# A change to a kernel

A Trainium2 kernel in Tile. Each change is traced through the code before it is run; then its result is given, and at the end why.

## The inputs

The reference program's inputs, by name, type and shape:

~~~text
x: float32 [128, 64, 512]
adj: float32 [64, 64]
L0_gnn_Wq: float32 [512, 512]
L0_gnn_bq: float32 [512]
L0_gnn_Wk: float32 [512, 512]
L0_gnn_bk: float32 [512]
L0_gnn_Wv: float32 [512, 512]
L0_gnn_bv: float32 [512]
L1_gnn_Wq: float32 [512, 512]
L1_gnn_bq: float32 [512]
L1_gnn_Wk: float32 [512, 512]
L1_gnn_bk: float32 [512]
L1_gnn_Wv: float32 [512, 512]
L1_gnn_bv: float32 [512]
L1_gnn_Wo: float32 [512, 512]
L1_gnn_bo: float32 [512]
L2_gnn_Wq: float32 [512, 512]
L2_gnn_Wk: float32 [512, 512]
L2_gnn_Wv: float32 [512, 512]
L3_gnn_w_qkv: float32 [512, 1536]
L3_gnn_w_proj: float32 [512, 512]
L3_gnn_b_proj: float32 [512]
L3_gnn_ln_gamma: float32 [512]
L3_gnn_ln_beta: float32 [512]
~~~

## The kernel

This version passes the check below.

~~~python
from contextlib import ExitStack
import heapq
import numpy as np
import concourse.bass as bass
import concourse.tile as tile
from concourse import mybir
from concourse.bass import ts
from concourse.masks import make_identity
from concourse._compat import with_exitstack
F32 = mybir.dt.float32
U16 = mybir.dt.uint16
AF = mybir.ActivationFunctionType
ALU = mybir.AluOpType
AX = mybir.AxisListType
P = 128
G = 64
D = 512
KC = D // P
HD = 64
NT = 4
T = NT * P
H2 = T // 2
LN_EPS = 1e-5
NEG = -1.0e9
MASKED = -1.0e30
QS = HD ** -0.5
W11, W21, W22, WT1, WT2, WT3, WT4 = range(7)
BLOCKS = {1: W11, 2: W21, 3: W22, 4: WT4, 5: WT1, 6: WT2, 7: WT3}
ORDER = (1, 6, 5, 2, 7, 3, 4)
class Engine:
    def __init__(self, plan, name):
        self.plan, self.name = plan, name
    def __getattr__(self, op):
        return lambda *a, **k: self.plan.record(self.name, op, a, k)
class Plan:
    def __init__(self, nc):
        self.nc = nc
        self.steps, self.products = [], []
        self.wrote, self.readers, self.known = {}, {}, {}
        self.group = None
        for e in ("tensor", "vector", "scalar", "gpsimd", "sync"):
            setattr(self, e, Engine(self, e))
    def grains(self, ap):
        key = (ap.tensor.name, ap.offset, ap.ap, ap.dtype)
        if key not in self.known:
            size = 2 if ap.dtype == U16 else 4
            space, dims = str(ap.space).upper(), [(st * size, n) for st, n in ap.ap]
            off = ap.offset * size
            if bass.MemoryType.DRAM in space or "HBM" in space:
                unit, halves = 1024, [0]
            else:
                (row, n), dims = dims[0], dims[1:]
                row = row or 4
                p0, off = divmod(off, row)
                halves = sorted({p0 // G, (p0 + n - 1) // G})
                unit = 4 * D if bass.MemoryType.PSUM in space else (4 if row < 4 * G else 4 * G)
            at = np.array([off])
            for st, n in dims:
                if st and n > 1:
                    k = np.arange(n) if st >= unit else np.unique(np.append(np.arange(0, n, max(1, unit // st)), n - 1))
                    at = np.unique((at[:, None] + k[None, :] * st))
            self.known[key] = [(key[0], h, int(g)) for g in np.unique(at // unit) for h in halves]
        return self.known[key]
    def record(self, eng, op, a, k):
        aps = [v for v in list(a) + list(k.values()) if isinstance(v, bass.AP)]
        reads = {g for v in aps[1:] for g in self.grains(v)}
        writes = set(self.grains(aps[0]))
        step = (eng, [(op, a, k)], reads, writes, *duration(eng, op, aps, a, k))
        if self.group is None:
            self.add(*step)
        elif self.group == []:
            self.group[:] = step
        else:
            g = self.group
            assert g[0] == eng
            g[1].extend(step[1])
            g[2].update(reads)
            g[3].update(writes)
            g[4] += step[4]
            g[5] = max(g[5], step[5])
    def begin(self):
        self.group = []
    def end(self, extra=0):
        g, self.group = self.group, None
        self.add(g[0], g[1], g[2], g[3], g[4] + extra, g[5])
    def add(self, eng, calls, reads, writes, busy, late):
        i = len(self.steps)
        deps = {self.wrote[g] for g in reads | writes if g in self.wrote}
        for g in writes:
            deps |= self.readers.pop(g, set())
            self.wrote[g] = i
        for g in reads:
            self.readers.setdefault(g, set()).add(i)
        deps.discard(i)
        if eng == "tensor":
            self.products.append(i)
        elif eng == "sync" and len(self.products) >= AHEAD:
            deps.add(self.products[-AHEAD])
        self.steps.append((eng, calls, deps, busy, late))
    def order(self):
        n = len(self.steps)
        wait = [len(s[2]) for s in self.steps]
        users = [[] for _ in range(n)]
        for i, s in enumerate(self.steps):
            for d in s[2]:
                users[d].append(i)
        rank = [i - RUSH * any(v.tensor.name.startswith("mm_") for c in s[1] for v in c[1][1:] if isinstance(v, bass.AP)) for i, s in enumerate(self.steps)]
        ready = [0.0] * n
        free = {e: 0.0 for e in ("tensor", "vector", "scalar", "gpsimd", "sync")}
        moved = 0.0
        port = 0.0
        soon = {e: [] for e in free}
        here = {e: [] for e in free}
        for i in range(n):
            if not wait[i]:
                heapq.heappush(soon[self.steps[i][0]], (0.0, rank[i], i))
        out = []
        while len(out) < n:
            best = None
            for e in free:
                while soon[e] and soon[e][0][0] <= free[e]:
                    heapq.heappush(here[e], heapq.heappop(soon[e])[1:])
                if here[e]:
                    at = free[e]
                elif soon[e]:
                    at = soon[e][0][0]
                else:
                    continue
                if best is None or at < best[0]:
                    best = (at, e)
            at, e = best
            if not here[e]:
                while soon[e] and soon[e][0][0] <= at:
                    heapq.heappush(here[e], heapq.heappop(soon[e])[1:])
            i = heapq.heappop(here[e])[1]
            eng, _, _, busy, late = self.steps[i]
            if e == "sync":
                moved = max(moved, at + 1400) + late / 180
                late = moved + 600 - at - busy
            elif e == "vector" and late == PORT:
                busy += max(0.0, free["gpsimd"] - at)
                port = at + busy
            elif e == "gpsimd":
                busy += max(0.0, port - at)
            free[e] = at + busy
            out.append((at, i))
            for u in users[i]:
                same = self.steps[u][0] == e
                ready[u] = max(ready[u], at + busy + (0.0 if same and e != "sync" else late))
                wait[u] -= 1
                if not wait[u]:
                    heapq.heappush(soon[self.steps[u][0]], (ready[u], rank[u], u))
        self.start = {i: at for at, i in out}
        self.span = max(free.values())
        return [i for _, i in sorted(out)]
    def issue(self):
        for i in self.order():
            eng, calls = self.steps[i][:2]
            for op, a, k in calls:
                getattr(getattr(self.nc, eng), op)(*a, **k)
class Ring:
    def __init__(self, pool, bufs):
        self.pool, self.bufs, self.tags = pool, bufs, {}
    def tile(self, shape, dtype, tag, name):
        size = int(np.prod(shape[1:]))
        have, used = self.tags.setdefault(tag, ([], [0]))
        i = used[0] % self.bufs
        used[0] += 1
        if i == len(have):
            have.append(self.pool.tile([shape[0], max(size, 8)], dtype, tag=f"{tag}_{i}", name=f"{tag}_{i}"))
        t = have[i]
        assert t.shape[1] >= size
        dims = "abcde"[: len(shape) - 1]
        if len(dims) == 1:
            return t[:, :size]
        return t[:, :size].rearrange(
            f"p ({' '.join(dims)}) -> p {' '.join(dims)}", **{d: k for d, k in zip(dims, shape[1:])}
        )
PORT = 150.5
RUSH = 60
AHEAD = 16
def duration(eng, op, aps, a, k):
    out = aps[0]
    n = out.free_size()
    if eng == "tensor":
        kdim, m = aps[1].partition_size(), aps[1].free_size()
        if op == "transpose":
            return 109, 200
        pass_ = max(n, P if m > HD else HD) * 0.842
        if m <= HD:
            pass_ = pass_ / (2 if kdim > HD else 4) + 1
        return 2 * pass_, 200
    if eng == "vector":
        n = max([n] + [v.free_size() for v in aps[1:]])
        if op == "bn_stats":
            return 590, 150
        if n <= HD:
            return 120, 150
        if out.dtype == U16:
            return 0.67 * n, PORT
        fixed = {"scalar_tensor_tensor": 140, "tensor_reduce": 100}.get(op, 85)
        two = sum(bass.MemoryType.PSUM not in str(v.space) and v.free_size() > HD for v in aps[1:]) > 1
        return fixed + n * 1.01, PORT if two else 150
    if eng == "scalar":
        own = isinstance(k.get("scale"), bass.AP)
        return max(240 + 0.49 * n, (1.32 if out.dtype == U16 else 1.4 if own else 0.95) * n), 170
    if eng == "gpsimd":
        if n <= HD:
            return (1010 if ALU.pow in a else 310), 120
        return n * (1.82 if n > D else 2.41), 120
    size = (2 if out.dtype == U16 else 4) * n * out.partition_size()
    return 1270 if k.get("transpose") else 520, size
@with_exitstack
def gnn_stack_kernel(
    ctx: ExitStack,
    tc: tile.TileContext,
    x, adj,
    wq0, bq0, wk0, bk0, wv0, bv0,
    wq1, bq1, wk1, bk1, wv1, bv1, wo1, bo1,
    wq2, wk2, wv2,
    wqkv3, wp3, bp3, gam3, bet3,
    out,
):
    nc = tc.nc
    ctx.enter_context(tc.manual_schedule())
    plan = Plan(nc)
    pe, dve, act, gps = plan.tensor, plan.vector, plan.scalar, plan.gpsimd
    NB = x.shape[0] * x.shape[1] // T
    xr = x.rearrange("b n d -> (b n) d").rearrange("(k t p) d -> k t p d", t=NT, p=P)
    outr = out.rearrange("b n d -> (b n) d").rearrange("(k t p) d -> k t p d", t=NT, p=P)
    def pool(name, bufs, **kw):
        return Ring(ctx.enter_context(tc.tile_pool(name=name, bufs=1, **kw)), bufs)
    const, wp, p1, p2, p4, p8, p3 = (
        pool("const", 1), pool("w", 4), pool("p1", 1), pool("p2", 2), pool("p4", 4), pool("p8", 8), pool("p3", 3),
    )
    rows = pool("rows", 3)
    sm = pool("sm", 4)
    dram = ctx.enter_context(tc.tile_pool(name="dram", bufs=1, space=bass.MemoryType.DRAM))
    ps_mm = pool("ps_mm", 3, space=bass.MemoryType.PSUM)
    ps_so = pool("ps_so", 2, space=bass.MemoryType.PSUM)
    ps_t = pool("ps_t", 1, space=bass.MemoryType.PSUM)
    ident = const.tile([P, P], F32, tag="ident", name="ident")
    make_identity(nc, ident)
    ones = const.tile([P, 1], F32, tag="ones", name="ones")
    gps.memset(ones, 1.0)
    mhalf = const.tile([P, 2 * NT], F32, tag="mhalf", name="mhalf")
    gps.memset(mhalf, -0.5)
    def dma(dst, src):
        plan.sync.dma_start(dst, src)
    def col(name, src):
        t = const.tile([P, KC], F32, tag=name, name=name)
        dma(t, src.rearrange("(c p) -> p c", p=P))
        return t
    def row_bc(name, src):
        t = rows.tile([P, D], F32, tag="row", name=name)
        dma(t, src.partition_broadcast(P))
        return t
    state = [
        [dram.tile([NT, P, D], F32, tag=f"x{l}_{k}", name=f"x{l}_{k}") for k in range(NB)]
        for l in range(3)
    ]
    def source(l, k):
        return xr[k] if l == 0 else state[l - 1][k]
    def target(l, k):
        return outr[k] if l == 3 else state[l][k]
    xins = {}
    def load_x(n):
        l, k = divmod(n, NB)
        xins[n] = []
        for t in range(NT):
            xt = p4.tile([P, D], F32, tag="xin", name=f"xin_{n}_{t}")
            dma(xt, source(l, k)[t])
            xins[n].append(xt)
    load_x(0)
    def load_w(name, src):
        w = wp.tile([P, 7, 2, H2], F32, tag="w", name=name)
        b12 = p2.tile([P, 2, H2], F32, tag="b12", name=f"b12_{name}")
        def part(i, j):
            return src[i * H2 : (i + 1) * H2, j * H2 : (j + 1) * H2].rearrange("(c p) f -> p c f", p=P)
        dma(w[:, W11], part(0, 0))
        dma(b12, part(0, 1))
        dma(w[:, W22], part(1, 1))
        dma(w[:, W21], part(1, 0))
        return w, b12
    def sums_w(w, b12, eng):
        tt = eng.tensor_tensor
        tt(w[:, WT1], b12, w[:, W11], ALU.subtract)
        tt(w[:, WT2], w[:, W22], w[:, WT1], ALU.subtract)
        yield 1
        tt(w[:, WT4], w[:, W21], w[:, WT2], ALU.subtract)
        tt(w[:, WT3], w[:, W22], b12, ALU.subtract)
    W = {}
    def weight(name, src, eng=gps):
        got = load_w(name, src)
        W[name] = got[0]
        yield 4
        yield from sums_w(*got, eng)
    def now(gen):
        for _ in gen:
            pass
    first = [load_w("q0", wq0)]
    adj2 = const.tile([P, G], F32, tag="adj2", name="adj2")
    for h in range(2):
        dma(adj2[h * G : (h + 1) * G, :], adj)
    bqc0, bkc0 = col("bq0", bq0), col("bk0", bk0)
    first += [load_w("k0", wk0)]
    bqc1, bkc1, bvc1 = col("bq1", bq1), col("bk1", bk1), col("bv1", bv1)
    mask0, mask1, mask3 = (const.tile([P, G], F32, tag=f"mask{l}", name=f"mask{l}") for l in (0, 1, 3))
    def make_masks():
        dve.tensor_scalar(mask0, adj2, 0.0, NEG / QS, ALU.is_equal, ALU.mult)
        dve.tensor_scalar(mask1, adj2, -1.0, 1.0, ALU.mult, ALU.add)
        dve.tensor_scalar(mask1, mask1, NEG / QS, None, ALU.mult)
        dve.tensor_scalar(mask3, adj2, 0.0, MASKED, ALU.is_equal, ALU.mult)
    R = {"b0": row_bc("b0", bv0)}
    xo_row = {0: "b0", 1: "b1", 3: "bet"}
    a2d = dram.tile([D, D], F32, tag="a2d", name="a2d")
    v2d = dram.tile([D, D], F32, tag="v2d", name="v2d")
    def raw(tag, src, nm):
        t = p1.tile([P, KC, D], F32, tag=tag, name=nm)
        dma(t, src.rearrange("(c p) f -> p c f", p=P))
        return t
    def fold():
        rq, rk = raw("oT", wq2, "rq"), raw("SO", wk2, "rk")
        yield 8
        for dc in range(KC):
            pa = ps_t.tile([P, D], F32, tag="t", name=f"pfa_{dc}")
            plan.begin()
            for ec in range(KC):
                pe.matmul(pa, rq[:, ec, ts(dc, P)], rk[:, ec, :], start=(ec == 0), stop=(ec == KC - 1))
            plan.end()
            f = p2.tile([P, D], F32, tag="z", name=f"fa_{dc}")
            act.copy(f, pa)
            yield 1
            dma(a2d[dc * P : (dc + 1) * P, :], f)
            yield 1
        rv, ro = raw("oT", wv2, "rv"), raw("SO", wo1, "ro")
        yield 8
        for dc in range(KC):
            pt = ps_t.tile([P, D], F32, tag="t", name=f"pft_{dc}")
            plan.begin()
            for ec in range(KC):
                pe.transpose(pt[:, ts(ec, P)], rv[:, ec, ts(dc, P)], ident)
            plan.end()
            f = p2.tile([P, D], F32, tag="z", name=f"ft_{dc}")
            act.copy(f, pt)
            yield 1
            dma(v2d[dc * P : (dc + 1) * P, :], f)
            yield 1
        bvm = p2.tile([P, KC, P], F32, tag="z", name="bvm")
        dve.tensor_copy(bvm, bvc1.unsqueeze(2).to_broadcast([P, KC, P]))
        pb = ps_t.tile([P, D], F32, tag="t", name="pb")
        plan.begin()
        for ec in range(KC):
            pe.matmul(pb, bvm[:, ec, :], ro[:, ec, :], start=(ec == 0), stop=(ec == KC - 1))
        plan.end()
        b1 = row_bc("b1", bo1)
        dve.tensor_tensor(b1, pb, b1, ALU.add)
        R["b1"] = b1
    def pow_mhalf(dst, src, eps, nm):
        n = dst.shape[1]
        t = sm.tile([P, n], F32, tag="ve", name=f"ve_{nm}")
        gps.tensor_scalar(t, src, eps, None, ALU.add)
        gps.tensor_tensor(dst, t, mhalf[:, :n], ALU.pow)
    def stats(mv, t, src, nm):
        st = sm.tile([P, 6], F32, tag="st", name=f"st_{nm}_{t}")
        dve.bn_stats(st, src)
        dve.bn_aggr(mv[:, t, :], st)
    def halves(t):
        return [t[:, 2 * j : 2 * j + 2, i * H2 : (i + 1) * H2] for i in range(2) for j in range(2)]
    hTs, Ss = {}, {}
    ready = set()
    def turn(dst, src, nm):
        zp = p4.tile([P, 2, D], U16, tag="zp", name=f"zp_{nm}")
        dve.tensor_copy(zp, src.bitcast(U16).rearrange("p (f w) -> p w f", w=2))
        hp = p3.tile([P, 2, KC, P], U16, tag="hp", name=f"hp_{nm}")
        plan.sync.dma_start(
            hp.rearrange("p w c t -> p (w c) t"), zp.rearrange("p w f -> p (w f)"), transpose=True
        )
        act.copy(dst.bitcast(U16).rearrange("p c (t w) -> p w c t", w=2), hp)
    def layer_norm(n):
        mv = sm.tile([P, NT, 2], F32, tag="mv", name=f"mv_{n}")
        rs = sm.tile([P, NT], F32, tag="rs", name=f"rs_{n}")
        nb = sm.tile([P, NT], F32, tag="nb", name=f"nb_{n}")
        def scales(at):
            pow_mhalf(rs[:, at], mv[:, at, 1], LN_EPS, f"{n}")
            dve.scalar_tensor_tensor(nb[:, at], mv[:, at, 0], -1.0, rs[:, at], ALU.mult, ALU.mult)
        for t in range(NT):
            stats(mv, t, xins[n][t], f"{n}")
            if n == 0:
                scales(slice(t, t + 1))
            if t % 2:
                yield 1
        if n:
            scales(slice(0, NT))
        yield 2
        hT = p2.tile([P, KC, T], F32, tag="hT", name=f"hT_{n}")
        hTs[n] = hT
        if n == 0:
            for t in range(NT):
                z = xins[n][t]
                act.activation(z, z, AF.Relu, bias=nb[:, t : t + 1], scale=rs[:, t : t + 1])
                pt = ps_t.tile([P, KC, P], F32, tag="t", name=f"pz_{n}_{t}")
                plan.begin()
                for c in range(KC):
                    pe.transpose(pt[:, c, :], z[:, ts(c, P)], ident)
                plan.end()
                act.copy(hT[:, :, ts(t, P)], pt)
        for t in range(NT) if n else ():
            z = xins[n][t]
            act.activation(z, z, AF.Relu, bias=nb[:, t : t + 1], scale=rs[:, t : t + 1])
            turn(hT[:, :, ts(t, P)], z, f"{n}_{t}")
            yield 1
        del xins[n]
        ready.add(("h", n))
        sums_of(n)
    def sums_x(tag, src, nm, eng):
        S = (p2 if tag == "S" else p1).tile([P, 4, 2, H2], F32, tag=tag, name=nm)
        x11, x12, x21, x22 = halves(src)
        tt = eng.tensor_tensor
        tt(S[:, 0], x21, x22, ALU.add)
        tt(S[:, 1], S[:, 0], x11, ALU.subtract)
        tt(S[:, 2], x11, x21, ALU.subtract)
        tt(S[:, 3], x12, S[:, 1], ALU.subtract)
        return {1: x11, 2: x12, 3: S[:, 3], 4: x22, 5: S[:, 0], 6: S[:, 1], 7: S[:, 2]}
    def prod_T(ps, w, xop, first):
        for f in range(2):
            for kc in range(2):
                pe.matmul(
                    ps[:, f * H2 : (f + 1) * H2], w[:, kc, ts(f, P)], xop[:, kc, :],
                    start=(first and f == 0 and kc == 0), stop=True, skip_group_check=True,
                )
    def prod_N(ps, w, xop, first):
        for t in range(2):
            for kc in range(2):
                pe.matmul(
                    ps[:, t * H2 : (t + 1) * H2], xop[:, kc, ts(t, P)], w[:, kc, :],
                    start=(first and t == 0 and kc == 0), stop=True, skip_group_check=True,
                )
    def projection(prod, w, xop, nm, emit):
        banks = {}
        tmp = {}
        def bank(i):
            banks[i] = ps_mm.tile([P, D], F32, tag="mm", name=f"pp{i}_{nm}")
            return banks[i]
        def tmp_tile(tag):
            tmp[tag] = p1.tile([P, D], F32, tag=tag, name=f"{tag}_{nm}")
            return tmp[tag]
        X = {1: 1, 2: 1, 6: 6, 7: 6, 5: 5, 3: 5, 4: 4}
        for i in ORDER:
            home = X[i]
            first = home == i
            ps = bank(home) if first else banks[home]
            plan.begin()
            prod(ps, w[:, BLOCKS[i]], xop()[i], first)
            plan.end()
            if i == 1:
                act.copy(tmp_tile("s1"), ps)
            elif i == 2:
                emit("Y11", ps)
            elif i == 6:
                dve.tensor_tensor(tmp_tile("u2"), ps, tmp["s1"], ALU.add)
                emit("u2", tmp["u2"])
            elif i == 5:
                emit("z5", ps, tmp_tile("z5"))
            elif i == 7:
                dve.tensor_tensor(tmp_tile("u3"), ps, tmp["s1"], ALU.add)
                emit("u3", tmp["u3"])
                emit("Y22", tmp["u3"], tmp["z5"])
            elif i == 4:
                emit("Y21", ps, tmp["u3"])
            elif i == 3:
                emit("Y12", ps, tmp["u2"])
            if i != ORDER[-1]:
                yield
    PLACE = {"Y11": (0, 0), "Y12": (0, 1), "Y21": (1, 0), "Y22": (1, 1)}
    def emit_plain(region):
        def emit(what, a, b=None):
            if what in ("u2", "u3"):
                return
            if what == "z5":
                act.copy(b, a)
                return
            dst = region(*PLACE[what])
            av = a.rearrange("p (u v) -> p u v", u=dst.shape[1])
            if what == "Y11":
                act.copy(dst, av)
                return
            bv = b.rearrange("p (u v) -> p u v", u=dst.shape[1])
            eng = gps if what == "Y22" else dve
            eng.tensor_tensor(dst, av, bv, ALU.add)
        return emit
    def emit_bias(region, bias):
        def emit(what, a, b=None):
            if what in ("u2", "u3"):
                return
            if what == "z5":
                for f in range(2):
                    act.activation(b[:, ts(f, H2)], a[:, ts(f, H2)], AF.Identity, bias=bias[:, 2 + f : 3 + f])
                return
            i, j = PLACE[what]
            dst = region(i, j)
            if what == "Y22":
                gps.tensor_tensor(
                    dst, a.rearrange("p (u v) -> p u v", u=2), b.rearrange("p (u v) -> p u v", u=2), ALU.add
                )
                return
            for f in range(2):
                bf = bias[:, 2 * j + f : 2 * j + f + 1]
                if what == "Y11":
                    act.activation(dst[:, f], a[:, ts(f, H2)], AF.Identity, bias=bf)
                else:
                    dve.scalar_tensor_tensor(dst[:, f], a[:, ts(f, H2)], bf, b[:, ts(f, H2)], ALU.add, ALU.add)
        return emit
    def region_T(t):
        return lambda i, j: t[:, 2 * j : 2 * j + 2, i * H2 : (i + 1) * H2]
    def region_N(t):
        return lambda i, j: t[:, 2 * i : 2 * i + 2, j * H2 : (j + 1) * H2]
    QUARTERS = ((0, 0), (1, 1), (0, 1), (1, 0))
    def half(i):
        return slice(i * G, (i + 1) * G)
    MASKS = {0: mask0, 1: mask1, 3: mask3}
    NS = 2 * KC * 2
    def scores(qT, kT, g, nm):
        pss = ps_so.tile([P, 2, 2, KC, G], F32, tag="so", name=f"pss_{nm}")
        for p in range(2):
            for c in range(KC):
                for h, x in QUARTERS:
                    b = h ^ x
                    at = ts(4 * g + 2 * p + b, G)
                    pe.matmul(
                        pss[half(x), b, p, c, :], qT[half(h), c, at], kT[half(h), c, at], start=True, stop=True
                    )
        return pss
    def attend(n, qT, kT, v, done):
        l = n // NB
        plan.begin()
        psss = [scores(qT, kT, g, f"{n}_{g}") for g in range(2)]
        plan.end(300)
        ss = [p2.tile([P, 2 * KC, 2, G], F32, tag="s", name=f"s_{n}_{g}") for g in range(2)]
        yield 1
        for s, pss in zip(ss, psss):
            for b in range(2):
                dve.tensor_tensor(
                    s[:, :, b, :], pss[:, b].rearrange("p q c j -> p (q c) j"),
                    MASKS[l].unsqueeze(1).to_broadcast([P, 2 * KC, G]), ALU.add,
                )
            sf = s.rearrange("p q b j -> p (q b) j")
            mx = sm.tile([P, NS], F32, tag="mx", name=f"mx_{n}")
            dve.tensor_reduce(mx, sf, AX.X, ALU.max)
            gps.tensor_tensor(sf, sf, mx.unsqueeze(2).to_broadcast([P, NS, G]), ALU.subtract)
            yield 2
        yield 1
        for s in ss:
            sf = s.rearrange("p q b j -> p (q b) j")
            act.activation(sf, sf, AF.Exp, scale=QS)
            sr = sm.tile([P, NS], F32, tag="sr", name=f"sr_{n}")
            dve.tensor_reduce(sr, sf, AX.X, ALU.add)
            dve.reciprocal(sr, sr)
            gps.tensor_tensor(sf, sf, sr.unsqueeze(2).to_broadcast([P, NS, G]), ALU.mult)
            yield 2
        yield 1
        aTs = []
        for s in ss:
            aT = p2.tile([P, 2, KC, P], F32, tag="aT", name=f"aT_{n}")
            aTs.append(aT)
            for p in range(2):
                if n < N - 1:
                    turn(aT[:, p], s[:, p * KC : (p + 1) * KC].rearrange("p c b j -> p (c b j)"), f"a_{n}_{p}")
                else:
                    pt = ps_mm.tile([P, KC, P], F32, tag="mm", name=f"pa_{n}_{p}")
                    plan.begin()
                    for c in range(KC):
                        pe.transpose(pt[:, c, :], s[:, p * KC + c].rearrange("p b j -> p (b j)"), ident)
                    plan.end()
                    act.copy(aT[:, p], pt)
                yield 1
        yield 1
        yield from done(aTs, v)
    def pieces(n, xo):
        l, k = divmod(n, NB)
        for g in range(2):
            at = slice(2 * g, 2 * g + 2)
            if l in (1, 3):
                yield xo[:, at, :], lambda d, at=at: d[at].rearrange("t p d -> p t d")
            else:
                yield xo[:, at, 0:H2], lambda d, at=at: d[at, :, 0:H2].rearrange("t p d -> p t d")
                for y in range(2):
                    yield (
                        xo[half(y), at, H2:],
                        lambda d, at=at, y=y: d[at, half(1 - y), H2:].rearrange("t p d -> p t d"),
                    )
    def store(n, xo):
        l, k = divmod(n, NB)
        for sb, dr in pieces(n, xo):
            dma(dr(target(l, k)), sb)
    xos = {}
    def load_xo(n):
        l, k = divmod(n, NB)
        xos[n] = p2.tile([P, NT, D], F32, tag="xo", name=f"xo_{n}")
        for sb, dr in pieces(n, xos[n]):
            dma(sb, dr(source(l, k)))
        yield 4
        if l in xo_row:
            row = R[xo_row[l]]
            for t in range(NT):
                gps.tensor_tensor(xos[n][:, t, :], xos[n][:, t, :], row, ALU.add)
                if t < NT - 1:
                    yield 1
        ready.add(("xo", n))
    def finish0(n):
        def done(aTs, v):
            assert ("xo", n) in ready and ("v", n) in ready
            plan.begin()
            pos = []
            for g, aT in enumerate(aTs):
                po = ps_so.tile([P, 2, 2, H2], F32, tag="so", name=f"po_{n}_{g}")
                pos.append(po)
                for p in range(2):
                    for c2 in range(2):
                        for h in range(2):
                            for b, y in QUARTERS:
                                j = b ^ y
                                f = c2 * P + h * HD
                                pe.matmul(
                                    po[half(y), j, p, f : f + HD], aT[half(b), p, 2 * j + c2, half(h ^ b)],
                                    v[half(b), 2 * g + p, j * H2 + f : j * H2 + f + HD], start=True, stop=True,
                                )
            plan.end(300)
            yield 1
            for g, po in enumerate(pos):
                for j in range(2):
                    xv = xos[n][:, 2 * g : 2 * g + 2, j * H2 : (j + 1) * H2]
                    dve.tensor_tensor(xv, po[:, j], xv, ALU.add)
            yield 1
            store(n, xos[n])
        return done
    oTs, SOs = {}, {}
    def finish13(n):
        def done(aTs, v):
            assert ("v", n) in ready
            oTs[n] = p1.tile([P, KC, T], F32, tag="oT", name=f"oT_{n}")
            plan.begin()
            pos = []
            for g, aT in enumerate(aTs):
                po = ps_so.tile([P, 2, 2, KC, G], F32, tag="so", name=f"po_{n}_{g}")
                pos.append(po)
                for p in range(2):
                    for c in range(KC):
                        for b, h in QUARTERS:
                            f = c * P + h * HD
                            pe.matmul(
                                po[half(h), b, p, c, :], v[half(b), 2 * g + p, f : f + HD],
                                aT[half(b), p, c, half(h ^ b)], start=True, stop=True,
                            )
            plan.end(300)
            yield 1
            o5 = oTs[n].rearrange("p c (t b i) -> p b t c i", b=2, i=G)
            for g, po in enumerate(pos):
                for b in range(2):
                    act.copy(o5[:, b, 2 * g : 2 * g + 2], po[:, b])
            if n < N - 1:
                yield 1
                SOs[n] = sums_x("SO", oTs[n], f"SO_{n}", gps)
        return done
    def emit_out1(n):
        xo = xos[n]
        reg = region_N(xo)
        def emit(what, a, b=None):
            v2 = lambda t: t.rearrange("p (u v) -> p u v", u=2)
            if what == "u2":
                gps.tensor_tensor(reg(0, 1), reg(0, 1), v2(a), ALU.add)
            elif what == "u3":
                gps.tensor_tensor(reg(1, 0), reg(1, 0), v2(a), ALU.add)
            elif what == "z5":
                act.copy(b, a)
            elif what == "Y11":
                dve.tensor_tensor(reg(0, 0), v2(a), reg(0, 0), ALU.add)
            elif what == "Y12":
                dve.tensor_tensor(reg(0, 1), v2(a), reg(0, 1), ALU.add)
            elif what == "Y21":
                dve.tensor_tensor(reg(1, 0), v2(a), reg(1, 0), ALU.add)
            else:
                gps.tensor_tensor(a, a, b, ALU.add)
                gps.tensor_tensor(reg(1, 1), reg(1, 1), v2(a), ALU.add)
        return emit
    def emit_out3(n, o):
        reg = region_N(o)
        bp = R["bp"]
        def bc(j):
            return bp[:, j * H2 : (j + 1) * H2].unsqueeze(1).to_broadcast([P, 2, H2])
        def emit(what, a, b=None):
            v2 = lambda t: t.rearrange("p (u v) -> p u v", u=2)
            if what == "u2":
                gps.tensor_tensor(v2(a), v2(a), bc(1), ALU.add)
            elif what == "u3":
                gps.tensor_tensor(reg(1, 0), v2(a), bc(0), ALU.add)
            elif what == "z5":
                dve.tensor_tensor(v2(b), v2(a), bc(1), ALU.add)
            elif what == "Y11":
                dve.tensor_tensor(reg(0, 0), v2(a), bc(0), ALU.add)
            elif what == "Y12":
                dve.tensor_tensor(reg(0, 1), v2(a), v2(b), ALU.add)
            elif what == "Y21":
                dve.tensor_tensor(reg(1, 0), v2(a), reg(1, 0), ALU.add)
            else:
                gps.tensor_tensor(reg(1, 1), v2(a), v2(b), ALU.add)
        return emit
    def tail1(n):
        yield 2
        store(n, xos[n])
    def tail3(n, o):
        xo = xos[n]
        mv = sm.tile([P, NT, 2], F32, tag="mv", name=f"mvo_{n}")
        rs = sm.tile([P, NT], F32, tag="rs", name=f"rso_{n}")
        yield 1
        for t in range(NT):
            stats(mv, t, o[:, t, :], f"o{n}")
            gps.tensor_tensor(xo[:, t, :], xo[:, t, :], o[:, t, :], ALU.add)
            yield t % 2
        pow_mhalf(rs, mv[:, :, 1], LN_EPS, f"o{n}")
        yield 1
        for t in range(NT):
            a = p2.tile([P, D], F32, tag="z", name=f"a_{n}_{t}")
            dve.scalar_tensor_tensor(a, o[:, t, :], mv[:, t, 0:1], R["gam"], ALU.subtract, ALU.mult)
            dve.scalar_tensor_tensor(xo[:, t, :], a, rs[:, t : t + 1], xo[:, t, :], ALU.mult, ALU.add)
            yield 1
        yield 1
        store(n, xo)
    def relate(n, hT, gT, v):
        prt = ps_so.tile([P, 2, D], F32, tag="so", name=f"pr_{n}")
        pr = prt[:, 0, : NT * G].rearrange("p (t i) -> p t i", t=NT)
        plan.begin()
        for p in range(NT):
            for kc in range(KC):
                for b in range(2):
                    at = ts(2 * p + b, G)
                    pe.matmul(
                        pr[half(b), p, :], hT[:, kc, at], gT[:, kc, at], start=(kc == 0), stop=(kc == KC - 1)
                    )
        plan.end(300)
        yield 1
        rel = p2.tile([P, NT, G], F32, tag="s", name=f"rel_{n}")
        dve.tensor_tensor(rel, pr, adj2.unsqueeze(1).to_broadcast([P, NT, G]), ALU.mult)
        yield 1
        sq = p2.tile([P, NT, G], F32, tag="aT", name=f"sq_{n}")
        act.activation(sq, rel, AF.Square)
        yield 6
        assert ("xo", n) in ready and ("v", n) in ready
        pqs = prt[:, 1, :NT], prt[:, 0, NT * G : NT * G + NT]
        pos = [ps_so.tile([P, 2, 2, H2], F32, tag="so", name=f"pv_{n}_0")]
        def weigh(g, po):
            for p in range(2):
                for b, y in QUARTERS:
                    j = b ^ y
                    pe.matmul(
                        po[half(y), j, p, :], rel[half(b), 2 * g + p, :],
                        v[half(b), 2 * g + p, j * H2 : (j + 1) * H2], start=True, stop=True,
                    )
        plan.begin()
        for p in range(NT):
            for b, y in QUARTERS:
                pe.matmul(
                    pqs[b ^ y][half(y), p : p + 1], sq[half(b), p, :], ones[half(b), :], start=True, stop=True
                )
        weigh(0, pos[0])
        plan.end(300)
        ss = sm.tile([P, 2, NT], F32, tag="ss", name=f"ss_{n}")
        for j in range(2):
            dve.tensor_copy(ss[:, j], pqs[j])
        pos.append(ps_so.tile([P, 2, 2, H2], F32, tag="so", name=f"pv_{n}_1"))
        plan.begin()
        weigh(1, pos[1])
        plan.end()
        rn = sm.tile([P, 2, NT], F32, tag="rn", name=f"rn_{n}")
        gps.tensor_tensor(rn.rearrange("p j t -> p (j t)"), ss.rearrange("p j t -> p (j t)"), mhalf, ALU.pow)
        yield 1
        for t in range(NT):
            for j in range(2):
                xo = xos[n][:, t, j * H2 : (j + 1) * H2]
                dve.scalar_tensor_tensor(xo, pos[t // 2][:, j, t % 2], rn[:, j, t : t + 1], xo, ALU.mult, ALU.add)
            yield t % 2
        store(n, xos[n])
    clock = [0]
    queue = []
    count = [0]
    def spawn(gen, delay=0):
        heapq.heappush(queue, (clock[0] + delay, count[0], gen))
        count[0] += 1
    def tick():
        while queue and queue[0][0] <= clock[0]:
            at, c, gen = heapq.heappop(queue)
            d = next(gen, None)
            if d is not None:
                heapq.heappush(queue, (clock[0] + d, count[0], gen))
                count[0] += 1
        clock[0] += 1
    def run(proj):
        while True:
            tick()
            if next(proj, "end") == "end":
                return
    def sums_of(n):
        assert ("h", n) in ready
        Ss[n] = sums_x("S", hTs[n], f"S_{n}", dve if n == 0 else gps)
    N = 4 * NB
    now(layer_norm(0))
    for name, got in zip(("q0", "k0"), first):
        W[name] = got[0]
        now(sums_w(*got, dve))
    now(weight("v0", wv0))
    make_masks()
    NAMES = {0: "qkv", 1: "qkv", 2: "av", 3: "qkv"}
    SRC = {
        "q1": wq1, "k1": wk1, "v1": wv1, "o1": wo1,
        "a2": a2d, "v2": v2d,
        "q3": wqkv3[:, 0:D], "k3": wqkv3[:, D : 2 * D], "v3": wqkv3[:, 2 * D :],
        "o3": wp3,
    }
    def want(name):
        spawn(weight(name, SRC[name]))
    pending_out = None
    for n in range(N):
        l, k = divmod(n, NB)
        last = k == NB - 1
        xop = lambda n=n: Ss[n]
        if n == 3 * NB // 16:
            spawn(fold(), 2)
        if l == 0 and k == 9 * NB // 16:
            want("q1")
        if l == 2 and k == NB // 2:
            R["bp"], R["gam"], R["bet"] = row_bc("bp", bp3), row_bc("gam", gam3), row_bc("bet", bet3)
        if n + 1 < N:
            load_x(n + 1)
            spawn(layer_norm(n + 1), 5 if l != 2 else 2)
        if l != 2:
            qT = p1.tile([P, KC, T], F32, tag="qT", name=f"qT_{n}")
            q_emit = emit_bias(region_T(qT), (bqc0, bqc1)[l]) if l < 2 else emit_plain(region_T(qT))
            run(projection(prod_T, W[f"q{l}"], xop, f"q_{n}", q_emit))
            if last and l < 2:
                want(("k1", "a2")[l])
            kT = p1.tile([P, KC, T], F32, tag="kT", name=f"kT_{n}")
            k_emit = emit_bias(region_T(kT), (bkc0, bkc1)[l]) if l < 2 else emit_plain(region_T(kT))
            run(projection(prod_T, W[f"k{l}"], xop, f"k_{n}", k_emit))
            if last and l < 2:
                want(("v1", "v2")[l])
            v = p1.tile([P, NT, D], F32, tag="v", name=f"v_{n}")
            done = finish0(n) if l == 0 else finish13(n)
            if l == 0:
                spawn(load_xo(n), 2)
            spawn(attend(n, qT, kT, v, done), 3)
            run(projection(prod_N, W[f"v{l}"], xop, f"v_{n}", emit_plain(region_N(v))))
            ready.add(("v", n))
            if last and l < 2:
                want(("o1", "q3")[l])
        else:
            gT = p1.tile([P, KC, T], F32, tag="qT", name=f"gT_{n}")
            run(projection(prod_T, W["a2"], xop, f"g_{n}", emit_plain(region_T(gT))))
            if last:
                want("v3")
            v = p1.tile([P, NT, D], F32, tag="v", name=f"v_{n}")
            spawn(relate(n, hTs[n], gT, v), 2)
            spawn(load_xo(n), 2)
            run(projection(prod_N, W["v2"], xop, f"v_{n}", emit_plain(region_N(v))))
            ready.add(("v", n))
            if last:
                want("o3")
        if pending_out is not None:
            m = pending_out
            lm = m // NB
            assert ("xo", m) in ready and m in SOs
            sop = lambda m=m: SOs[m]
            if lm == 1:
                run(projection(prod_N, W["o1"], sop, f"o_{m}", emit_out1(m)))
                spawn(tail1(m))
                if m == 2 * NB - 1:
                    want("k3")
            else:
                o = p1.tile([P, NT, D], F32, tag="kT", name=f"o_{m}")
                run(projection(prod_N, W["o3"], sop, f"o_{m}", emit_out3(m, o)))
                spawn(tail3(m, o))
        pending_out = n if l in (1, 3) else None
        if l in (1, 3):
            spawn(load_xo(n), 4)
        if n == N - 4:
            w12 = p2.tile([P, 2, H2], F32, tag="b12", name="w12")
            dma(w12, wp3[0:H2, H2:].rearrange("(c p) f -> p c f", p=P))
    while queue:
        tick()
    m = N - 1
    o3 = p1.tile([P, NT, D], F32, tag="kT", name="o_last")
    mv = sm.tile([P, NT, 2], F32, tag="mv", name="mv_last")
    rs = sm.tile([P, NT], F32, tag="rs", name="rs_last")
    for t in range(NT):
        ps = ps_mm.tile([P, D], F32, tag="mm", name=f"pl_{t}")
        plan.begin()
        for j in range(2):
            for kc in range(KC):
                w = ((W["o3"][:, W11], w12), (W["o3"][:, W21], W["o3"][:, W22]))[kc // 2][j]
                pe.matmul(
                    ps[:, j * H2 : (j + 1) * H2], oTs[m][:, kc, ts(t, P)], w[:, kc % 2, :],
                    start=(j == 0 and kc == 0), stop=True, skip_group_check=True,
                )
        plan.end()
        o, xo = o3[:, t, :], xos[m][:, t, :]
        dve.tensor_tensor(o, ps, R["bp"], ALU.add)
        stats(mv, t, o, "last")
        at = slice(t, t + 1)
        pow_mhalf(rs[:, at], mv[:, at, 1], LN_EPS, f"last{t}")
        gps.tensor_tensor(xo, xo, o, ALU.add)
        a = p2.tile([P, D], F32, tag="z", name=f"a_last_{t}")
        dve.scalar_tensor_tensor(a, o, mv[:, t, 0:1], R["gam"], ALU.subtract, ALU.mult)
        dve.scalar_tensor_tensor(xo, a, rs[:, at], xo, ALU.mult, ALU.add)
        dma(target(3, NB - 1)[t], xo)
    plan.issue()
_INS = [
    "x", "adj",
    "L0_gnn_Wq", "L0_gnn_bq", "L0_gnn_Wk", "L0_gnn_bk", "L0_gnn_Wv", "L0_gnn_bv",
    "L1_gnn_Wq", "L1_gnn_bq", "L1_gnn_Wk", "L1_gnn_bk", "L1_gnn_Wv", "L1_gnn_bv", "L1_gnn_Wo", "L1_gnn_bo",
    "L2_gnn_Wq", "L2_gnn_Wk", "L2_gnn_Wv",
    "L3_gnn_w_qkv", "L3_gnn_w_proj", "L3_gnn_b_proj", "L3_gnn_ln_gamma", "L3_gnn_ln_beta",
]
_OUTS = [((128, 64, 512), "float32")]
def kernel(**inputs):
    import numpy as _np
    import concourse.bacc as _bacc
    import concourse.tile as _tile
    from concourse import mybir as _mybir
    from concourse.bass_utils import run_bass_kernel_spmd as _run
    nc = _bacc.Bacc("TRN2", target_bir_lowering=False, num_devices=1)
    arrays, args = {}, []
    for name in _INS:
        a = _np.ascontiguousarray(inputs[name])
        arrays[f"in_{name}_dram"] = a
        args.append(nc.dram_tensor(f"in_{name}_dram", a.shape, _mybir.dt.from_np(a.dtype), kind="ExternalInput").ap())
    for i, (shape, dtype) in enumerate(_OUTS):
        dt = _mybir.dt.from_np(_np.dtype(dtype))
        args.append(nc.dram_tensor(f"out_{i}_dram", shape, dt, kind="ExternalOutput").ap())
    with _tile.TileContext(nc) as tc:
        gnn_stack_kernel(tc, *args)
    r = _run(nc, [arrays], core_ids=[0])
    got = tuple(r.results[0][f"out_{i}_dram"] for i in range(len(_OUTS)))
    return got[0]
~~~

## The check

Each version is built for the chip and then run in the instruction-level simulator with its race detector on. The run must end, and the outputs must be finite and agree with the reference within bounds. A version can fail by a data race, a semaphore race, a deadlock, NaN or inf, wrong values, a read of memory that it has not written, or a refusal by the build. The simulator fills memory that was never written with NaN and refuses most reads of bytes that still belong to an earlier tile. Tile gives a tile its slot at its first write; tiles of one tag take their slots in the order in which the code first writes them, while other ready work may be reordered; a deadlock over slots is found when the kernel is built. The race detector takes semaphore waits and drains, with what follows from them, as order. Queue order serves between TensorE's matmuls and transposes, except in the row-tile case below; on another engine it does not order a compute instruction's write after an earlier compute instruction's read, whatever the distance. It also counts as data races, when nothing orders them, two engines on one PSUM bank and 32-partition quadrant, reads included; two matmuls from different row tiles of one tiling mode into one bank and quadrant; and two Pool instructions in which different Q7 cores both read or both write the same 16 partitions, the cores being counted from each operand's start partition. A wait on an engine's compute instruction covers its earlier compute instructions. Most reads of SBUF or PSUM bytes last written under another tensor's name are refused, padding included.

## Change 1, to the kernel above

~~~diff
--- before.py
+++ after.py
@@ -333,29 +333,14 @@
             yield 1
             dma(a2d[dc * P : (dc + 1) * P, :], f)
             yield 1
-        rv, ro = raw("oT", wv2, "rv"), raw("SO", wo1, "ro")
+        rv = raw("oT", wv2, "rv")
         yield 8
-        for dc in range(KC):
-            pt = ps_t.tile([P, D], F32, tag="t", name=f"pft_{dc}")
-            plan.begin()
-            for ec in range(KC):
-                pe.transpose(pt[:, ts(ec, P)], rv[:, ec, ts(dc, P)], ident)
-            plan.end()
-            f = p2.tile([P, D], F32, tag="z", name=f"ft_{dc}")
-            act.copy(f, pt)
+        for ec in range(KC):
+            f = p2.tile([P, KC, P], F32, tag="z", name=f"ft_{ec}")
+            turn(f, rv[:, ec, :], f"v2_{ec}")
             yield 1
-            dma(v2d[dc * P : (dc + 1) * P, :], f)
+            dma(v2d.rearrange("(c p) e -> p c e", p=P)[:, :, ts(ec, P)], f)
             yield 1
-        bvm = p2.tile([P, KC, P], F32, tag="z", name="bvm")
-        dve.tensor_copy(bvm, bvc1.unsqueeze(2).to_broadcast([P, KC, P]))
-        pb = ps_t.tile([P, D], F32, tag="t", name="pb")
-        plan.begin()
-        for ec in range(KC):
-            pe.matmul(pb, bvm[:, ec, :], ro[:, ec, :], start=(ec == 0), stop=(ec == KC - 1))
-        plan.end()
-        b1 = row_bc("b1", bo1)
-        dve.tensor_tensor(b1, pb, b1, ALU.add)
-        R["b1"] = b1
     def pow_mhalf(dst, src, eps, nm):
         n = dst.shape[1]
         t = sm.tile([P, n], F32, tag="ve", name=f"ve_{nm}")
@@ -367,7 +352,7 @@
         dve.bn_aggr(mv[:, t, :], st)
     def halves(t):
         return [t[:, 2 * j : 2 * j + 2, i * H2 : (i + 1) * H2] for i in range(2) for j in range(2)]
-    hTs, Ss = {}, {}
+    hTs, Ss, vs = {}, {}, {}
     ready = set()
     def turn(dst, src, nm):
         zp = p4.tile([P, 2, D], U16, tag="zp", name=f"zp_{nm}")
@@ -399,12 +384,12 @@
             for t in range(NT):
                 z = xins[n][t]
                 act.activation(z, z, AF.Relu, bias=nb[:, t : t + 1], scale=rs[:, t : t + 1])
-                pt = ps_t.tile([P, KC, P], F32, tag="t", name=f"pz_{n}_{t}")
+                pt = ps_mm.tile([P, KC, P], F32, tag="mm", name=f"pz_{n}_{t}")
                 plan.begin()
                 for c in range(KC):
                     pe.transpose(pt[:, c, :], z[:, ts(c, P)], ident)
                 plan.end()
-                act.copy(hT[:, :, ts(t, P)], pt)
+                (dve.tensor_copy if t else act.copy)(hT[:, :, ts(t, P)], pt)
         for t in range(NT) if n else ():
             z = xins[n][t]
             act.activation(z, z, AF.Relu, bias=nb[:, t : t + 1], scale=rs[:, t : t + 1])
@@ -657,7 +642,12 @@
             o5 = oTs[n].rearrange("p c (t b i) -> p b t c i", b=2, i=G)
             for g, po in enumerate(pos):
                 for b in range(2):
-                    act.copy(o5[:, b, 2 * g : 2 * g + 2], po[:, b])
+                    at = o5[:, b, 2 * g : 2 * g + 2]
+                    if n // NB == 1:
+                        bias = bvc1.unsqueeze(1).unsqueeze(3).to_broadcast([P, 2, KC, G])
+                        dve.tensor_tensor(at, po[:, b], bias, ALU.add)
+                    else:
+                        act.copy(at, po[:, b])
             if n < N - 1:
                 yield 1
                 SOs[n] = sums_x("SO", oTs[n], f"SO_{n}", gps)
@@ -726,60 +716,64 @@
             yield 1
         yield 1
         store(n, xo)
-    def relate(n, hT, gT, v):
-        prt = ps_so.tile([P, 2, D], F32, tag="so", name=f"pr_{n}")
-        pr = prt[:, 0, : NT * G].rearrange("p (t i) -> p t i", t=NT)
+    held = []
+    def relate(n, hT=None, gT=None):
+        prt = ps_t.tile([P, D], F32, tag="t", name=f"pr_{n}")
+        pr = prt[:, : NT * G].rearrange("p (t i) -> p t i", t=NT)
+        pqs = [prt[:, NT * G + NT * j : NT * G + NT * (j + 1)] for j in range(2)]
+        old = held.pop() if held else None
         plan.begin()
-        for p in range(NT):
-            for kc in range(KC):
-                for b in range(2):
-                    at = ts(2 * p + b, G)
+        if old:
+            m, rel, sq, v = old
+            assert ("xo", m) in ready and ("v", m) in ready
+            for p in range(NT):
+                for b, y in QUARTERS:
                     pe.matmul(
-                        pr[half(b), p, :], hT[:, kc, at], gT[:, kc, at], start=(kc == 0), stop=(kc == KC - 1)
+                        pqs[b ^ y][half(y), p : p + 1], sq[half(b), p, :], ones[half(b), :], start=True, stop=True
                     )
+            pos = []
+            for g in range(2):
+                po = ps_so.tile([P, 2, 2, H2], F32, tag="so", name=f"pv_{m}_{g}")
+                pos.append(po)
+                for p in range(2):
+                    for b, y in QUARTERS:
+                        j = b ^ y
+                        pe.matmul(
+                            po[half(y), j, p, :], rel[half(b), 2 * g + p, :],
+                            v[half(b), 2 * g + p, j * H2 : (j + 1) * H2], start=True, stop=True,
+                        )
+        if hT is not None:
+            for p in range(NT):
+                for kc in range(KC):
+                    for b in range(2):
+                        at = ts(2 * p + b, G)
+                        pe.matmul(
+                            pr[half(b), p, :], hT[:, kc, at], gT[:, kc, at], start=(kc == 0), stop=(kc == KC - 1)
+                        )
         plan.end(300)
+        if hT is not None:
+            rel = p2.tile([P, NT, G], F32, tag="s", name=f"rel_{n}")
+            sq = p2.tile([P, NT, G], F32, tag="aT", name=f"sq_{n}")
+            held.append((n, rel, sq, vs[n]))
+        if old:
+            ss = sm.tile([P, 2, NT], F32, tag="ss", name=f"ss_{m}")
+            for j in range(2):
+                dve.tensor_copy(ss[:, j], pqs[j])
+            rn = sm.tile([P, 2, NT], F32, tag="rn", name=f"rn_{m}")
+            gps.tensor_tensor(rn.rearrange("p j t -> p (j t)"), ss.rearrange("p j t -> p (j t)"), mhalf, ALU.pow)
+        if hT is not None:
+            dve.tensor_tensor(rel, pr, adj2.unsqueeze(1).to_broadcast([P, NT, G]), ALU.mult)
+            act.activation(sq, rel, AF.Square)
         yield 1
-        rel = p2.tile([P, NT, G], F32, tag="s", name=f"rel_{n}")
-        dve.tensor_tensor(rel, pr, adj2.unsqueeze(1).to_broadcast([P, NT, G]), ALU.mult)
-        yield 1
-        sq = p2.tile([P, NT, G], F32, tag="aT", name=f"sq_{n}")
-        act.activation(sq, rel, AF.Square)
-        yield 6
-        assert ("xo", n) in ready and ("v", n) in ready
-        pqs = prt[:, 1, :NT], prt[:, 0, NT * G : NT * G + NT]
-        pos = [ps_so.tile([P, 2, 2, H2], F32, tag="so", name=f"pv_{n}_0")]
-        def weigh(g, po):
-            for p in range(2):
-                for b, y in QUARTERS:
-                    j = b ^ y
-                    pe.matmul(
-                        po[half(y), j, p, :], rel[half(b), 2 * g + p, :],
-                        v[half(b), 2 * g + p, j * H2 : (j + 1) * H2], start=True, stop=True,
+        if old:
+            for t in range(NT):
+                for j in range(2):
+                    xo = xos[m][:, t, j * H2 : (j + 1) * H2]
+                    dve.scalar_tensor_tensor(
+                        xo, pos[t // 2][:, j, t % 2], rn[:, j, t : t + 1], xo, ALU.mult, ALU.add
                     )
-        plan.begin()
-        for p in range(NT):
-            for b, y in QUARTERS:
-                pe.matmul(
-                    pqs[b ^ y][half(y), p : p + 1], sq[half(b), p, :], ones[half(b), :], start=True, stop=True
-                )
-        weigh(0, pos[0])
-        plan.end(300)
-        ss = sm.tile([P, 2, NT], F32, tag="ss", name=f"ss_{n}")
-        for j in range(2):
-            dve.tensor_copy(ss[:, j], pqs[j])
-        pos.append(ps_so.tile([P, 2, 2, H2], F32, tag="so", name=f"pv_{n}_1"))
-        plan.begin()
-        weigh(1, pos[1])
-        plan.end()
-        rn = sm.tile([P, 2, NT], F32, tag="rn", name=f"rn_{n}")
-        gps.tensor_tensor(rn.rearrange("p j t -> p (j t)"), ss.rearrange("p j t -> p (j t)"), mhalf, ALU.pow)
-        yield 1
-        for t in range(NT):
-            for j in range(2):
-                xo = xos[n][:, t, j * H2 : (j + 1) * H2]
-                dve.scalar_tensor_tensor(xo, pos[t // 2][:, j, t % 2], rn[:, j, t : t + 1], xo, ALU.mult, ALU.add)
-            yield t % 2
-        store(n, xos[n])
+                yield t % 2
+            store(m, xos[m])
     clock = [0]
     queue = []
     count = [0]
@@ -818,13 +812,30 @@
     }
     def want(name):
         spawn(weight(name, SRC[name]))
-    pending_out = None
+    pending = []
+    def project(n):
+        if not pending:
+            return
+        m = pending.pop()
+        assert ("xo", m) in ready and m in SOs
+        sop = lambda: SOs[m]
+        if m // NB == 1:
+            run(projection(prod_N, W["o1"], sop, f"o_{m}", emit_out1(m)))
+            spawn(tail1(m))
+            if m == 2 * NB - 1:
+                want("k3")
+        else:
+            ring, tag = (p1, "kT") if m < N - 2 else (wp, "w")
+            o = ring.tile([P, NT, D], F32, tag=tag, name=f"o_{m}")
+            run(projection(prod_N, W["o3"], sop, f"o_{m}", emit_out3(m, o)))
+            spawn(tail3(m, o))
     for n in range(N):
         l, k = divmod(n, NB)
         last = k == NB - 1
         xop = lambda n=n: Ss[n]
         if n == 3 * NB // 16:
             spawn(fold(), 2)
+            R["b1"] = row_bc("b1", bo1)
         if l == 0 and k == 9 * NB // 16:
             want("q1")
         if l == 2 and k == NB // 2:
@@ -832,6 +843,8 @@
         if n + 1 < N:
             load_x(n + 1)
             spawn(layer_norm(n + 1), 5 if l != 2 else 2)
+        if n == 3 * NB:
+            spawn(relate(n), 5)
         if l != 2:
             qT = p1.tile([P, KC, T], F32, tag="qT", name=f"qT_{n}")
             q_emit = emit_bias(region_T(qT), (bqc0, bqc1)[l]) if l < 2 else emit_plain(region_T(qT))
@@ -847,7 +860,9 @@
             done = finish0(n) if l == 0 else finish13(n)
             if l == 0:
                 spawn(load_xo(n), 2)
-            spawn(attend(n, qT, kT, v, done), 3)
+            spawn(attend(n, qT, kT, v, done), 3 if n < N - 1 else 0)
+            if n == N - 1:
+                project(n)
             run(projection(prod_N, W[f"v{l}"], xop, f"v_{n}", emit_plain(region_N(v))))
             ready.add(("v", n))
             if last and l < 2:
@@ -857,29 +872,16 @@
             run(projection(prod_T, W["a2"], xop, f"g_{n}", emit_plain(region_T(gT))))
             if last:
                 want("v3")
-            v = p1.tile([P, NT, D], F32, tag="v", name=f"v_{n}")
-            spawn(relate(n, hTs[n], gT, v), 2)
-            spawn(load_xo(n), 2)
+            v = vs[n] = p1.tile([P, NT, D], F32, tag="v", name=f"v_{n}")
+            spawn(relate(n, hTs[n], gT), 2)
+            spawn(load_xo(n), 6)
             run(projection(prod_N, W["v2"], xop, f"v_{n}", emit_plain(region_N(v))))
             ready.add(("v", n))
             if last:
                 want("o3")
-        if pending_out is not None:
-            m = pending_out
-            lm = m // NB
-            assert ("xo", m) in ready and m in SOs
-            sop = lambda m=m: SOs[m]
-            if lm == 1:
-                run(projection(prod_N, W["o1"], sop, f"o_{m}", emit_out1(m)))
-                spawn(tail1(m))
-                if m == 2 * NB - 1:
-                    want("k3")
-            else:
-                o = p1.tile([P, NT, D], F32, tag="kT", name=f"o_{m}")
-                run(projection(prod_N, W["o3"], sop, f"o_{m}", emit_out3(m, o)))
-                spawn(tail3(m, o))
-        pending_out = n if l in (1, 3) else None
+        project(n)
         if l in (1, 3):
+            pending.append(n)
             spawn(load_xo(n), 4)
         if n == N - 4:
             w12 = p2.tile([P, 2, H2], F32, tag="b12", name="w12")
@@ -887,7 +889,7 @@
     while queue:
         tick()
     m = N - 1
-    o3 = p1.tile([P, NT, D], F32, tag="kT", name="o_last")
+    o3 = wp.tile([P, NT, D], F32, tag="w", name="o_last")
     mv = sm.tile([P, NT, 2], F32, tag="mv", name="mv_last")
     rs = sm.tile([P, NT], F32, tag="rs", name="rs_last")
     for t in range(NT):
~~~

### Trace

1. Hunks, in order (NB = 16, N = 64, layer 2 is n = 32..47).
- `fold`: `v2d` is built by `turn` (tags "zp", "hp", "z"); `ro`, `bvm`, `pb` and the folded `b1` are removed.
- New dict `vs`.
- `layer_norm(0)`: `pt` moves from `ps_t` to `ps_mm`; copies for t > 0 go to VectorE.
- `finish13`: layer 1 adds `bvc1` on VectorE while evacuating `po`.
- `relate`: `prt` becomes one `ps_t` tile [P, D]; `pr` and both `pqs` are in it; the second half of block m is deferred to `relate(m+1)`.
- `project`: the output projection as a function; `o_62` goes to `wp` tag "w".
- Main loop: `b1` is plain `bo1`; `relate(48)` drains; `load_xo` delay 6 in layer 2; at n = 63 `attend` has delay 0 and `project` runs before the v projection.
- `o_last` goes to tag "w".

2. `fold`. Does `v2d` keep its layout? `turn` gives `f[p, c, t] = rv[t, ec, c*P+p] = wv2[ec*P+t, c*P+p]`, and the DMA puts it at `v2d[c*P+p, ec*P+t]`. The old code wrote `v2d[dc*P+p, ec*P+t]` with the same value. ec = 0..3 covers all 512 columns. The transposing DMA is issued from `plan.sync`, so there is still one transposing stream. Layout kept.

3. Bias move. The old `b1` was `bv1 @ wo1 + bo1`. Softmax rows are multiplied by `sr`, so they sum to 1, and adding `bv1` to `oT` before `o1` gives the same total. `po[half(h), b, p, c, :]` holds feature `c*P + partition`, and `bvc1[p, c]` is `bv1[c*P+p]`; the broadcast [P, 2, KC, G] lines c up with c. One input is in PSUM and one in SBUF, both starting at partition 0, which is legal on VectorE. The "row" ring still runs b0 slot 0, b1 slot 1, bp slot 2, gam slot 0, bet slot 1.

4. `layer_norm(0)`. Ring of 3: t = 0, 1, 2, 3 take mm_0, mm_1, mm_2, mm_0. ScalarE reads mm_0 at t = 0; the t = 3 transposes overwrite those bytes and so depend on that read, and VectorE reads after them. Each bank has one engine at a time.

5. Deferred `relate`, record order. Is `v` of block m overwritten first? Tag "v" has one slot. With the v projection starting at clock c, `ORDER` gives product 1 at c, 6 at c+1, then the tick at c+2 runs `relate(n)`, product 5 writes only `z5`, and product 2 emits "Y11", the first write of `v`, at c+3. The reads of the old `v` are recorded one tick earlier, so `Plan.add` makes the write depend on them.
- Asserts: `load_xo(m)` starts at c+6 and is ready at c+10; `relate(m+1)` runs at c+16 or later. For m = 47, iteration 48 begins at c+7 and `relate(48)` runs at c+12. Both hold.
- "xo" has two slots: `relate(n)` stores `xos[n-1]` at c+5; `load_xo(n)` takes the slot of n-2, stored one iteration before.
- "s" and "aT" have two slots each: `rel_n` and `rel_{n-1}` alternate. For n = 32, `attend(31)` reads its `aT` at tick 19 after its v projection starts, and `relate(32)` writes at tick 23.
None of these fails.

6. PSUM layout of `prt`. [P, 512] fp32 is 2 KiB per partition, one bank. `pr` is columns 0..255, `pqs[0]` columns 256..259, `pqs[1]` columns 260..263. The old line `pqs = prt[:, 1, :NT], prt[:, 0, NT * G : NT * G + NT]` put the two in different banks of a [P, 2, D] tile. The matmul is `pe.matmul(pqs[b ^ y][half(y), p : p + 1], sq[half(b), p, :], ones[half(b), :], ...)`: K = 64, M = 64, row tile from b, output partitions from y. For n = 33, m = 32, p = 0:
- (b, y) = (0, 0): rows 0..63, partitions 0..63, column 256.
- (1, 1): rows 64..127, partitions 64..127, column 256.
- (0, 1): rows 0..63, partitions 64..127, column 260.
- (1, 0): rows 64..127, partitions 0..63, column 260.
p = 1, 2, 3 repeat this at columns 257/261 up to 259/263.

7. Do two row tiles meet in one bank and quadrant? In the old layout each bank and half had one row tile, since j = b ^ y chose the bank. Now quadrants 2 and 3 take (1, 1) and then at once (0, 1), and quadrants 0 and 1 take (0, 0) and (1, 0), all in the same 64 by 64 tiling mode. The Trainium skill, "PSUM — Partial Sum Buffer", states that different row tiles may not access one bank at the same time, that software must synchronise them, and that disjoint columns do not avoid a collision. The sixteen matmuls lie in one `plan.begin()`/`plan.end(300)` group, issued back to back; the 300 only feeds the timing estimate. The kernel adds no wait, and Tile gives two TensorE instructions queue order only, which does not serve across row tiles. The check counts this pair as a data race. `relate(32)` has `old = None` and skips the block, so n = 33 is the first trip, and it recurs through n = 48.

8. Rest of `relate`. The `po` matmuls keep [P, 2, 2, H2] with j as the bank, so each bank and half has one row tile; g = 0, 1 use the two `ps_so` slots. The `pr` matmuls have K = 128; their `start=(kc == 0)` clears bits, not data, so `pqs` survives, and the two halves accumulate in different quadrants. Only VectorE reads `prt`. At n = 48 `pr` is neither written nor read.

9. n = 63. `SOs[62]` is set at tick 21 after its v projection starts and `project` runs at tick 28; `xo` 62 is ready 11 ticks into iteration 63, before tick 14. With `attend` at tick 0, the o projection spans ticks 0..6 and v spans 7..13. With banks A, B, C: products 1, 6, 5, 2 at ticks 7..10 use A, B, C, A. The transposes at ticks 11, 12, 13 take A, B, C, each after the last consumer of that bank ("Y11", `u3`, "Y12") is recorded; product 4 takes A after the copy. `done` runs at tick 16 with v ready since 13.

10. Tag "w", four slots: q0 0, k0 1, v0 2, q1 3, k1 0, v1 1, o1 2, a2 3, v2 0, q3 1, k3 2, v3 3, o3 0. `o_62` takes slot 1 (q3, last read by `q_63` before it) and `o_last` slot 2 (k3, likewise finished). 2048 elements fit in 3584; v3 and o3 stay intact. No tile grows, and PSUM stays at 3 + 4 + 1 = 8 banks.

11. Weighing. The asserts, sizes and operands give the build no ground to refuse, and layers 0 and 1 trace clean. The one fault found is that of steps 6 and 7: norm-sum matmuls from row tiles 0 and 64 into one bank and quadrant of `pr_33` with only queue order between them, on every schedule. The run is expected to stop there with a data race.

Verdict before the run: it fails with a data race (chance of passing: 6 in 100).

### Result

The version failed with a data race.

~~~text
PsumBankConflict: PSUM bank conflict (core 0): PE WRITE(t_0_231) and the earlier PE WRITE(t_0_231) both use PSUM bank 7, partitions 64-95, and nothing orders them: the earlier instruction is PE instruction #7390 and engine PE is only synchronized with PE instructions through #7376. PSUM collision: two Tensor Engine matmuls from different row tiles (stationary operands at SBUF partitions 64 and 0, tiling mode 64x64) write the same PSUM bank quadrant (partitions 64-127 and 64-127) without ordering. The PE array runs different row tiles of one tiling mode concurrently; on trn2 this is NRT error 1004 (PSUM_COLLISION) at 4 or more fp32 columns per matmul and silently wrong sums at 1-2 columns.
Prior Instruction I-11703 :  PE Matmult out=[dt.float32@t_0_231_set+33024:[[512, 64], [1, 1]]] in=[dt.float32@ones_0_100_set+512:[[8, 64], [1, 1]], dt.float32@aT_0_218_set+65536:[[1024, 64], [1, 64]]] start_tensor_calc=True stop_tensor_calc=True tile_size=(64, 64) tile_position=(64, 64) 
Current Instruction I-11704 :  PE Matmult out=[dt.float32@t_0_231_set+33028:[[512, 64], [1, 1]]] in=[dt.float32@ones_0_100_set:[[8, 64], [1, 1]], dt.float32@aT_0_218_set:[[1024, 64], [1, 64]]] start_tensor_calc=True stop_tensor_calc=True tile_size=(64, 64) tile_position=(0, 64) 
~~~

## Trying a fix

Steps 6 and 7 found this fault. Matmuls I-11703 and I-11704 are (1, 1), then (0, 1): row tiles 64 and 0, offsets +33024 and +33028 (columns 256 and 260), `prt` in bank 7. The repair needs one row tile for every norm sum.

~~~diff
--- before.py
+++ after.py
@@ -242,6 +242,6 @@
     ident = const.tile([P, P], F32, tag="ident", name="ident")
     make_identity(nc, ident)
-    ones = const.tile([P, 1], F32, tag="ones", name="ones")
-    gps.memset(ones, 1.0)
+    sel = const.tile([P, 2], F32, tag="sel", name="sel")
+    dve.tensor_reduce(sel, ident.rearrange("p (b j) -> p b j", b=2), AX.X, ALU.add)
     mhalf = const.tile([P, 2 * NT], F32, tag="mhalf", name="mhalf")
     gps.memset(mhalf, -0.5)
@@ -730,5 +730,5 @@
                 for b, y in QUARTERS:
                     pe.matmul(
-                        pqs[b ^ y][half(y), p : p + 1], sq[half(b), p, :], ones[half(b), :], start=True, stop=True
+                        pqs[b ^ y][half(y), p : p + 1], sq[:, p, :], sel[:, b : b + 1], start=True, stop=True
                     )
             pos = []
~~~

Each norm sum now contracts all 128 partitions; `sel` is one in half b and zero elsewhere, so the sum keeps its value. K = 128, M = 64 is the row tile and mode of the `pr` matmuls in the same bank, and PSUM stays at eight banks. `sel` comes from the finite `ident`, and `sq` is written in full. The remaining risk is a second fault in the deferred schedule or at n = 63, which the first one hid. Chance of passing: 85 in 100.

The patched version passed the check.

The pass confirms that the norm sums no longer collide and that no second fault lay behind them; it was not run on a chip. The patch cures the fault with no added wait and keeps the deferred `relate`. It gives up the chance for norm sums of two row tiles to overlap. "The repair needs one row tile for every norm sum" is too strict: one row tile for each bank and quadrant is enough.

## Why change 1 failed

Queue order does not separate TensorE writes from different row tiles of one tiling mode into one bank and quadrant; the message and the Trainium skill, "PSUM — Partial Sum Buffer", agree on this. Before the change, `pqs[b ^ y]` chose the bank and so protected these lines. On a chip the failing version can give wrong results: these matmuls write one column, for which that page reports silently wrong sums.

The trace in hindsight. The trace's verdict was right, and steps 6 and 7 decided it. One detail of step 5 is false, without effect: the slots that `load_xo(32)` and `load_xo(33)` take are stored by `tail1(30)` and `tail1(31)` two ticks into the same iteration, still before the load, not one iteration before. Step 7 took Tile's queue-only order to hold under `tc.manual_schedule()`, whose code is not printed; the message confirms that nothing ordered the pair. Step 9 traced three of the four transposes at n = 63; the fourth, at tick 14, takes bank B. The trace named no second fault, and the pass of the patched version, which changes only the norm sums in `relate` and the constant that they read, agrees with the conclusions of steps 2 to 5 and 8 to 10.

To carry over. When a change packs PSUM outputs from two banks into one, list the row tile, bank and output quadrants of each matmul with K below 128, and check that no bank and quadrant is written from two row tiles of one tiling mode without a wait. Disjoint columns do not separate them.
